# A change to a kernel

A Trainium2 kernel in raw Bass for eight cores. Each change is traced through the code before it is run; then its result is given, and at the end why.

## The inputs

From the reference program:

~~~python
kernel_name = 'mk_seq_preln_d1_jaxref_r8_b2f98b'
_drawn_inputs = setup_inputs
def setup_inputs(seed: int=0):
    np.random.seed(seed)
    _w = jnp.asarray
    def _L0_attn_setup():
        import jax, jax.numpy as jnp
        import numpy as np
        N_HEADS = 32
        ROPE_THETA = 10000.0
        def _rope_cos_sin(sl, head_dim, dtype):
            inv_freq = 1.0 / ROPE_THETA ** (jnp.arange(0, head_dim, 2, dtype=jnp.float32) / head_dim)
            pos = jnp.arange(sl, dtype=jnp.float32)
            freqs = pos[:, None] * inv_freq[None, :]
            emb = jnp.concatenate([freqs, freqs], axis=-1)
            return (jnp.cos(emb).astype(dtype), jnp.sin(emb).astype(dtype))
        def _rotate_half(x):
            h = x.shape[-1] // 2
            return jnp.concatenate([-x[..., h:], x[..., :h]], axis=-1)
        key = jax.random.key(seed)
        ks = jax.random.split(key, 5)
        bs, sl, hs = (2, 256, 512)
        scale = hs ** (-0.5)
        return {'hidden_states': jax.random.normal(ks[0], (bs, sl, hs), jnp.float32), 'wq': jax.random.normal(ks[1], (hs, hs), jnp.float32) * scale, 'wk': jax.random.normal(ks[2], (hs, hs), jnp.float32) * scale, 'wv': jax.random.normal(ks[3], (hs, hs), jnp.float32) * scale, 'wo': jax.random.normal(ks[4], (hs, hs), jnp.float32) * scale}
    _L0_attn_in = _L0_attn_setup()
    def _L0_ffn_setup():
        import jax, jax.numpy as jnp
        import numpy as np
        import math
        B, S, IN, OUT = (4, 256, 512, 512)
        E, R, K = (8, 64, 128)
        SCALE = 64.0 / 64.0
        MULTIPLIER = 1.0
        key = jax.random.key(seed)
        ks = jax.random.split(key, 6)
        return {'x': jax.random.normal(ks[0], (B, S, IN), jnp.float32), 'W_org': jax.random.normal(ks[1], (OUT, IN), jnp.float32) * 0.02, 'lora_down': jax.random.normal(ks[2], (E, IN, R), jnp.float32) * 0.02, 'lora_up': jax.random.normal(ks[3], (E, R, OUT), jnp.float32) * 0.02, 'lora_keys': jax.random.normal(ks[4], (E, K), jnp.float32), 'Wq': jax.random.normal(ks[5], (K, IN), jnp.float32) * 0.02}
    _L0_ffn_in = _L0_ffn_setup()
    _d = {'L0_attn_hidden_states': _L0_attn_in['hidden_states'], 'L0_attn_wq': _L0_attn_in['wq'], 'L0_attn_wk': _L0_attn_in['wk'], 'L0_attn_wv': _L0_attn_in['wv'], 'L0_attn_wo': _L0_attn_in['wo'], 'L0_ffn_W_org': _L0_ffn_in['W_org'], 'L0_ffn_lora_down': _L0_ffn_in['lora_down'], 'L0_ffn_lora_up': _L0_ffn_in['lora_up'], 'L0_ffn_lora_keys': _L0_ffn_in['lora_keys'], 'L0_ffn_Wq': _L0_ffn_in['Wq']}
    _x0 = _d['L0_attn_hidden_states']
    _d['L0_attn_hidden_states'] = jax.random.normal(jax.random.fold_in(jax.random.key(seed), 1), (2, 1024, 512), dtype=_x0.dtype)
    del _x0
    return _d
def setup_inputs(seed=0):
    import zlib
    import numpy as np
    out = dict(_drawn_inputs(seed))
    spreads = {}
    factors = {'L0_ffn_lora_keys': 23.6, 'L0_ffn_Wq': 27.221}
    for name, (base, spread) in spreads.items():
        noise = np.random.default_rng([zlib.crc32(name.encode()), seed]).standard_normal(out[name].shape)
        drawn = base * np.exp(spread * noise) if base else spread * noise
        out[name] = jnp.asarray(drawn.astype(out[name].dtype))
    for name, factor in factors.items():
        out[name] = (out[name] * factor).astype(out[name].dtype)
    return out
~~~

## The kernel

This version passes the check below. Parts that the changes do not touch are left out, as marked.

~~~python
from contextlib import ExitStack
import concourse.bass as bass
from concourse import mybir
ALU = mybir.AluOpType
ACT = mybir.ActivationFunctionType
AX = mybir.AxisListType
F32 = mybir.dt.float32
F32R = mybir.dt.float32r
BF16 = mybir.dt.bfloat16
P = 128
CORES = 8
HEADS = 32
THETA = 10000.0
EPS = 1e-5
EXPERTS, RANK, KEY = 8, 64, 128
EARLY_BLOCKS = {1: [(0, 0)], 2: [(0, 1)], 3: [(1, 0)], 4: [(1, 1)], 9: [(0, 2)], 10: [(1, 2)], 11: [(2, 0), (2, 1)]}
DMA = 16
# ... lines 18 to 20 left out
class Sizes:
    def __init__(s, seq, dim):
        s.S, s.D = seq, dim
        s.HD = dim // HEADS
        s.HALF = s.HD // 2
        s.DC = dim // P
        s.CT = 512
        s.NC = seq // s.CT
        s.TT = s.CT // P
# ... lines 30 to 35 left out
        s.ER = EXPERTS * RANK // P
# ... lines 37 to 41 left out
def exact_product(pe, out, a_hi, a_lo, b_hi, b_lo, first, last, **how):
    pe.matmul(out, a_hi, b_hi, start=first, stop=False, **how)
    pe.matmul(out, a_hi, b_lo, start=False, stop=False, **how)
    return pe.matmul(out, a_lo, b_hi, start=False, stop=last, **how)
NEWTON_STEPS = 4
def rsqrt_newton(dve, small, s_step, base, s_sqrt, roots):
# ... lines 48 to 53 left out
    dve.scalar_tensor_tensor(out=t, in0=t, scalar=0.25, in1=h, op0=ALU.mult, op1=ALU.add).then_inc(s_step, 1)
# ... lines 55 to 57 left out
class Stacks:
    def __init__(s, nc, z, sb, sem):
        s.z = z
        s.q = [sb(f"q_stack{n}", [P, z.NC, z.GH, z.CT], BF16) for n in range(2)]
        s.k = [sb(f"k_stack{n}", [P, z.NC, z.GH, z.CT], BF16) for n in range(2)]
# ... lines 63 to 65 left out
        s.parts = {n: nc.dram_tensor(f"{n}_parts", [z.NC * z.G, 3, 2, z.HALF, z.GH, z.CT], BF16,
                                     kind="Internal").ap() for n in "qk"}
    def third(s, sb):
        z = s.z
        s.q.append(sb("q_stack2", [P, z.NC, z.GH, z.CT], BF16))
        s.k.append(sb("k_stack2", [P, z.NC, z.GH, z.CT], BF16))
    def load(s, sp, g, tc):
# ... lines 73 to 75 left out
        for part, n in Q_RUNS:
            sp.dma_start(s.q[par][row:row + z.HD * n, tc].rearrange("p h t -> p (h t)"),
                         own_q[z.HD * part:z.HD * (part + n)]).then_inc(s.s_loaded[par][tc], DMA)
            row += z.HD * n
        row = 0
        for part, times in K_PARTS:
            src = own_k[z.HD * part:z.HD * (part + 1)].rearrange("(a p) t -> a p t", a=1)
            sp.dma_start(s.k[par][row:row + z.HD * times, tc].rearrange("p h t -> p (h t)"),
                         src.broadcast_to([times, z.HD, z.GH * z.CT])).then_inc(s.s_loaded[par][tc], DMA)
            row += z.HD * times
    def loaded(s, eng, g, tc):
        eng.wait_ge(s.s_loaded[g % RING][tc], DMA * STACK_LOADS * (g // RING + 1))
class RowMax:
    AHEAD = 11
    SPREAD = [0, 4, 7, 10, 12, 17, 21, 25, 29, 33, 36, 38, 40]
    def __init__(s, nc, z, c, stacks, sb, sem):
# ... lines 92 to 102 left out
        def tiles(qc):
            for qt in range(z.TT):
                for kc in range(qc + 1):
                    width = z.CT if kc < qc else (qt + 1) * P
                    n = z.CT // width
# ... lines 108 to 122 left out
        s.before = s.turn_at[0, z.NC - 1] + 1
# ... lines 124 to 132 left out
    def fill(s, pe, banks, lo, hi):
        z = s.z
        for k in range(lo, hi):
# ... lines 136 to 146 left out
            for j in range(heads):
                mm = pe.matmul(bank[:, j * width:(j + 1) * width], s.stacks.q[par][0:z.ROWS, qc, h0 + j, qt * P:(qt + 1) * P],
                               s.stacks.k[par][0:z.ROWS, kc, h0 + j, 0:width],
                               start=(j == 0), stop=(kc < qc), skip_group_check=True)
            if kc == qc:
                last_keys = bank[:, 0:heads * width].rearrange("p (h k) -> p h k", h=heads)[:, :, width - P:]
                after = s.c["causal"][:, :].rearrange("p (a k) -> p a k", a=1).broadcast_to([P, heads, P])
                mm = pe.matmul(last_keys, s.c["ident_b"][:, :], after, start=False, stop=True, skip_group_check=True)
            mm.then_inc(s.s_item, 1)
# ... lines 156 to 163 left out
    def take(s, dve, banks, lo, hi):
        z = s.z
        for k in range(lo, hi):
# ... lines 167 to 169 left out
            if kind == "turn":
                wait(dve, s.s_rows[what], DMA * g)
# ... lines 172 to 189 left out
    def load_rows(s, act, g, qc):
        act.wait_ge(s.s_taken, s.turn_at[g, qc] + 1)
        act.dma_start(s.stacks.q[g % RING][s.z.ROWS:s.z.ROWS + MP, qc], s.rows[qc][:, :]).then_inc(s.s_rows[qc], DMA)
class Values:
# ... lines 194 to 199 left out
    def copy(s, pool, g, chunk):
        z = s.z
        to = s.group[g % 2][:, chunk * z.TT:(chunk + 1) * z.TT, :, 0:z.HD]
        pool.tensor_copy(to.rearrange("p t h f -> p (t h) f"),
                         s.all[:, chunk, g].rearrange("p t (h f) -> p (t h) f", f=z.HD)).then_inc(s.s_group, 1)
    def residual(s):
        return s.all[:, :, :, :, :].rearrange("p c g t f -> p (c g t f)").rearrange("p (n d) -> p n d", n=s.z.KT)
class Finish:
    def __init__(s, nc, z, c, sb, sem):
        s.z, s.c = z, c
        s.LAST = z.G // 2 - 1
        s.raw = sb("out_raw", [P, z.NC, z.CT], F32)
# ... lines 212 to 235 left out
    def rows_out(s, sp, g):
        sp.wait_ge(s.s_raw, s.z.NC * (g + 1))
        sp.dma_start(s.bounce[g].rearrange("h r t -> (h r) t"),
                     s.raw[:, :, :].rearrange("p c t -> p (c t)")).then_inc(s.s_bounce, DMA)
    def sums_in(s, sp, g):
        z = s.z
        sp.wait_ge(s.s_bounce, DMA * (g + 1))
        wait(sp, s.s_back, DMA * g)
        sp.dma_start(s.sums[:, :], s.bounce[g][:, z.HD].rearrange("h (x y) -> h x y", x=P // z.GH)).then_inc(s.s_sums, DMA)
    def rows_in(s, sp, g):
        z, half = s.z, 64 * (g % 2)
        sp.wait_ge(s.s_bounce, DMA * (g + 1))
        wait(sp, s.s_div, g // 2)
        sp.dma_start(s.num[half:half + 64, :], s.bounce[g][:, 0:z.HD]).then_inc(s.s_num, DMA)
    def invert(s, dve, g):
        dve.wait_ge(s.s_sums, DMA * (g + 1))
        dve.reciprocal(s.sums[:, :], s.sums[:, :]).then_inc(s.s_inv, 1)
    def inverse_out(s, sp, g):
        sp.wait_ge(s.s_inv, g + 1)
        sp.dma_start(s.inverse[g].rearrange("h (x y) -> h x y", x=P // s.z.GH), s.sums[:, :]).then_inc(s.s_back, DMA)
    def inverse_in(s, sp, g):
        z, half = s.z, 64 * (g % 2)
        sp.wait_ge(s.s_back, DMA * (g + 1))
        one = s.inverse[g:g + 1].rearrange("a h t -> h a t").broadcast_to([z.GH, z.HD, z.S])
        sp.dma_start(s.inv[half:half + 64, :], one).then_inc(s.s_spread, DMA)
    def divide(s, eng, pair):
        eng.wait_ge(s.s_num, DMA * (2 * pair + 2))
        eng.wait_ge(s.s_spread, DMA * (2 * pair + 2))
        wait(eng, s.s_lo, pair)
        eng.tensor_tensor(s.attn[:, :], s.num[:, :], s.inv[:, :], ALU.mult).then_inc(s.s_div, 1)
    def upper(s, eng, copy, pair):
        eng.wait_ge(s.s_div, pair + 1)
        copy(s.hi[:, pair, :], s.attn[:, :]).then_inc(s.s_hi, 1)
# ... lines 269 to 271 left out
    def divide_first(s, dve):
        dve.wait_ge(s.s_num, DMA * (s.z.G - 1))
        dve.wait_ge(s.s_spread, DMA * (s.z.G - 1))
# ... lines 275 to 283 left out
    def turn_last(s, pe, chunk, bank):
        z = s.z
        pe.wait_ge(s.s_raw, z.NC * (z.G - 1) + chunk + 1)
        for t in range(z.TT):
            mm = pe.transpose(bank[:, t * P:(t + 1) * P], s.raw[:, chunk, t * P:(t + 1) * P], s.c["ident"][:, :])
        mm.then_inc(s.s_turned, 1)
# ... lines 290 to 299 left out
    def turn_back(s, pe, chunk, bank):
        pe.wait_ge(s.s_last, chunk + 1)
        for t in range(s.z.TT):
            mm = pe.matmul(bank[64:, t * P:(t + 1) * P], s.attn_last[:, t].rearrange("p h f -> p (h f)"), s.c["ident"][:, :],
                           start=True, stop=True)
        mm.then_inc(s.s_rows, 1)
    def cols(s, chunk):
        return slice(chunk * s.z.CT, (chunk + 1) * s.z.CT)
    def upper_last(s, eng, copy, chunk, bank):
        eng.wait_ge(s.s_rows, chunk + 1)
        copy(s.hi[64:, s.LAST, s.cols(chunk)], bank[64:, :]).then_inc(s.s_hi, 1)
    def lower_last(s, dve, chunk, bank):
        cols = s.cols(chunk)
        dve.wait_ge(s.s_hi, s.LAST + chunk + 2)
        dve.tensor_tensor(s.lo[64:, s.LAST, cols], bank[64:, :], s.hi[64:, s.LAST, cols].bitcast(F32),
                          ALU.subtract).then_inc(s.s_lo, 1)
def project_tile(pe, z, c, finish, bank, n, blocks):
    cols = slice(n * P, (n + 1) * P)
    for k in blocks:
        pe.wait_ge(finish.s_lo, k + 1 + (n // z.TT + 1 if k == finish.LAST else 0))
        mm = exact_product(pe, bank, finish.hi[:, k, cols], finish.lo[:, k, cols], c["wo_hi"][:, k], c["wo_lo"][:, k],
                           k == 0, k == finish.LAST, skip_group_check=True)
    return mm
def layer_kernel(nc, z, x, w_in, rope, w_o, w_org, down_t, up, keys_t, wq, out):
    with ExitStack() as keep:
        def sb(name, shape, dt):
            return keep.enter_context(nc.sbuf_tensor(name, shape, dt))
        def sem(name):
            return keep.enter_context(nc.semaphore(name))
        c = {
            "ident": sb("ident", [P, P], F32),
# ... lines 331 to 340 left out
        for name, blocks, width in (("wo", z.DC, z.D), ("down", z.ER, z.D), ("w_org", 1, z.D), ("up", z.ER, P),
                                    ("wq", 1, z.D), ("keys", 1, EXPERTS)):
            c[name] = sb(name, [P, blocks, width], F32)
        for name in ("wo", "down"):
# ... lines 345 to 348 left out
        pairs = [keep.enter_context(nc.psum_tensor(f"bank_pair{n}", [P, 2, z.CT], F32)) for n in range(2)]
        singles = [keep.enter_context(nc.psum_tensor(f"bank{n}", [P, z.CT], F32)) for n in range(4, 8)]
        attention_phase(nc, z, c, x, (w_o, down_t, w_org, up, wq, keys_t), stacks, row_max, values, finish, pairs, singles)
        banks = [pair[:, n] for pair in pairs for n in range(2)] + [bank[:, :] for bank in singles]
        ffn_phase(nc, z, c, values, finish, banks, out)
def project_phase(nc, z, c, x, w_in, rope, stacks, row_max, values):
    NU = z.NU
    QKC = 2 * z.D
    with ExitStack() as ctx:
        def sb(name, shape, dt):
            return ctx.enter_context(nc.sbuf_tensor(name, shape, dt))
        def sem(name):
            return ctx.enter_context(nc.semaphore(name))
# ... lines 362 to 364 left out
        parts = [sb(f"parts{n}", [P, 3, 2, z.CT], BF16) for n in range(2)]
# ... lines 366 to 368 left out
        xhi = sb("xhi", [P, z.NC, z.DC, z.CT], F32R)
        xlo = sb("xlo", [P, z.NC, z.DC, z.CT], F32R)
        table = sb("table", [P, z.NC, 2, z.CT], F32)
        prod = sb("prod", [P, 2, 4, z.CT], F32)
        rot = sb("rot", [P, 2, 2, z.CT], F32)
        rest = wraw[0][:, 0:2 * z.CT].rearrange("p (e t) -> p e t", e=2)
# ... lines 375 to 378 left out
        pu = ctx.enter_context(nc.psum_tensor("pu", [P, 2, 2, z.CT], F32))
        pv = ctx.enter_context(nc.psum_tensor("pv", [P, z.D], F32))
        spare = ctx.enter_context(nc.psum_tensor("spare_bank", [P, z.CT], F32))
# ... lines 382 to 406 left out
        SECTIONS = [slice(n * z.D, (n + 1) * z.D) for n in range(3)]
# ... lines 408 to 418 left out
        def store_part(eng, i, p, part):
# ... lines 420 to 422 left out
            for half in range(2):
                dst = to[g:g + z.GH, part, half].rearrange("g e h t -> g (e h) t")
                eng.dma_start(dst, parts[n % 3][:, part, half, :]).then_inc(s_put[n % 3], DMA)
        @block.sync
        def _(sp):
            def load_x(i):
                wait(sp, s_xn, z.TT * i)
                for t in range(z.TT):
                    row = i * z.CT + t * P
                    sp.dma_start(xin[:, t, :], x[row:row + P, :]).then_inc(s_x[t], DMA)
# ... lines 433 to 438 left out
            def load_first_stacks(g, tc):
# ... lines 440 to 442 left out
                for n in first:
                    sp.wait_ge(s_put[n % 3], 6 * DMA * (n // 3 + 1))
                stacks.load(sp, g, tc)
            load_x(0)
            for n, cols in enumerate(SECTIONS):
                for k in range(z.DC):
                    sp.dma_start(wraw[k][:, cols], w_in[k * P:(k + 1) * P, cols]).then_inc(s_wraw[n], DMA)
                if n < z.NC:
                    sp.dma_start(table[:, n], rope[n]).then_inc(s_table[n], DMA)
# ... lines 452 to 462 left out
            for n in range(NU * z.NC - 3, NU * z.NC):
                sp.wait_ge(s_put[n % 3], 6 * DMA * (n // 3 + 1))
        def split_rest(eng, n, k):
            cols = SECTIONS[n]
            eng.wait_ge(s_whi, n * z.DC + k + 1)
            eng.tensor_tensor(wlo[:, k, cols], wraw[k][:, cols], whi[:, k, cols].bitcast(F32), ALU.subtract).then_inc(s_wlo[n], 1)
# ... lines 469 to 476 left out
        def _(pool):
            pool.memset(c["ident"][:, :], 0.0).then_inc(s_setup, 1)
# ... lines 479 to 481 left out
            for m in (c["ident"], c["ident_b"]):
# ... lines 483 to 486 left out
            def rotate(i):
                for u in range(NU):
# ... lines 489 to 495 left out
                    pool.tensor_tensor(ro[:, 1], pr[:, 2], pr[:, 3], ALU.add).then_inc(s_rot, 1)
# ... lines 497 to 523 left out
            for chunk in range(z.NC):
                pool.wait_ge(s_vout, z.TT * (chunk + 1))
                values.copy(pool, 0, chunk)
        @block.scalar
        def _(act):
# ... lines 529 to 531 left out
            def upper(i, t):
                act.wait_ge(s_tr, z.TT * i + t + 1)
                act.copy(x_tile(xhi, i, t), turned(i, t)).then_inc(s_xhi, 1)
            def part1(i, u):
                n = NU * i + u
                wait(act, s_put[n % 3], 6 * DMA * (n // 3))
# ... lines 538 to 541 left out
                act.copy(parts[n % 3][:, 0], rot[:, n % 2]).then_inc(s_p1, 1)
            def part2(i, u):
                act.wait_ge(s_rest, NU * i + u + 1)
                act.copy(parts[(NU * i + u) % 3][:, 1], rest[:, :, :]).then_inc(s_p2, 1)
# ... lines 546 to 548 left out
            def store_v(n):
                act.wait_ge(s_v, n + 1)
                act.copy(values.all[:, n // z.TT, :, n % z.TT, :], v_bank(n).rearrange("p (g f) -> p g f", g=z.G)).then_inc(s_vout, 1)
            def whole_hi(n, blocks=range(z.DC)):
                act.wait_ge(s_wraw[n], DMA * z.DC)
                for k in blocks:
                    act.copy(whi[:, k, SECTIONS[n]], wraw[k][:, SECTIONS[n]]).then_inc(s_whi, 1)
# ... lines 556 to 583 left out
        def _(dve):
            def ln_stats(i):
                base = LN_STEPS * i
                for t in range(z.TT):
                    dve.wait_ge(s_x[t], DMA * (i + 1))
# ... lines 589 to 595 left out
                dve.tensor_scalar(small[:, 0], mv[:, :, 1], EPS, None, ALU.add).then_inc(s_ln, 1)
# ... lines 597 to 617 left out
            def units(i, first=0):
                dve.wait_ge(s_table[i], DMA)
# ... lines 620 to 639 left out
            dve.wait_ge(s_table[0], DMA)
# ... lines 641 to 647 left out
        def _(pe):
            pe.wait_ge(c["s_const"], 3)
            def transpose(i, t):
                pe.wait_ge(s_xn, z.TT * i + t + 1)
                wait(pe, s_xlo, i * (z.TT + t - 1))
                for k in range(z.DC):
                    mm = pe.transpose(turned(i, t)[:, k, :], xn[:, t, k * P:(k + 1) * P], c["ident"][:, :])
                mm.then_inc(s_tr, 1)
            def first_half_unit(out, col):
# ... lines 657 to 663 left out
                for k in range(z.DC):
                    mm = pe.matmul(out, whi[:, k, col], xlo[:, 0, k], start=False, stop=(k == z.DC - 1))
                return mm
            def unit(i, p):
                n, u = NU * i + p, ORDER[i][p]
                wait(pe, s_prod, 2 * n - 2)
                for half in range(2):
                    col = slice(u * 2 * P + half * P, u * 2 * P + (half + 1) * P)
                    if n == 0 and half == 0:
                        mm = first_half_unit(pu[:, 0, 0, :], col)
                        continue
                    for k in range(z.DC):
                        if i == 0 and half == 0 and u % z.SG == 0:
                            pe.wait_ge(s_wlo[u // z.SG], k + 1)
                        mm = exact_product(pe, pu[:, p % 2, half, :], whi[:, k, col], wlo[:, k, col],
                                           xhi[:, i, k], xlo[:, i, k], k == 0, k == z.DC - 1)
                mm.then_inc(s_unit, 1)
            def project_v(n, k):
# ... lines 682 to 688 left out
                mm = exact_product(pe, v_bank(n), x_tile(xhi, i, t)[:, k], x_tile(xlo, i, t)[:, k],
                                   whi[:, k, QKC:], wlo[:, k, QKC:], k == 0, k == z.DC - 1)
                if k == z.DC - 1:
                    mm.then_inc(s_v, 1)
# ... lines 693 to 716 left out
def attention_phase(nc, z, c, x, weights, stacks, row_max, values, finish, st, singles):
# ... lines 718 to 721 left out
    WEIGHTS = ("wo", "down", "w_org", "up", "wq", "keys")
# ... lines 723 to 725 left out
    with ExitStack() as ctx:
        def sb(name, shape, dt):
            return ctx.enter_context(nc.sbuf_tensor(name, shape, dt))
        def sem(name):
            return ctx.enter_context(nc.semaphore(name))
        qs, ks = stacks.q, stacks.k
        probs = [sb(f"probs{n}", [P, z.GH, z.CT], F32) for n in range(RING)]
# ... lines 733 to 742 left out
        pieces = [(n, k) for n in ("wo", "down") for k in range(z.DC)]
# ... lines 744 to 746 left out
        def evacuate(eng, copy, g, qc):
            eng.wait_ge(s_pv, NS * g + (z.TT if qc == 0 else NS))
            wait(eng, finish.s_bounce, DMA * g)
            copy(finish.raw[:, qc, :], po[:, :]).then_inc(finish.s_raw, 1)
        @block.sync
        def _(sp):
# ... lines 753 to 756 left out
            def load_residual():
                sp.wait_ge(values.s_group, z.NC * z.G)
                sp.dma_start(values.residual(), x.rearrange("(t p) d -> p t d", p=P)).then_inc(c["s_residual"], DMA)
            for g in range(z.G):
# ... lines 761 to 764 left out
                if g == 0:
                    sp.wait_ge(row_max.s_rows[1], DMA)
                    for name, src in zip(WEIGHTS, weights):
                        sp.dma_start(c[name][:, :, :], src.rearrange("(a p) n -> p a n", p=P)).then_inc(c["s_weights"], DMA)
# ... lines 769 to 787 left out
        def _(pool):
# ... lines 789 to 799 left out
            for g in range(z.G):
                pair = (g - 4) // 2
                for step in range(NS):
                    if step in MASKED:
                        mask(g, step)
                    if step == 3 and g + 1 < z.G:
                        wait(pool, s_pv, NS * g)
                        for chunk in range(z.NC):
                            values.copy(pool, g + 1, chunk)
# ... lines 809 to 816 left out
        def _(act):
            def exps(g, step, pair):
                n = NS * g + step
                w = z.CT - q0(step)
# ... lines 821 to 824 left out
            for g in range(z.G):
                pair = (g - 4) // 2
                for step in range(NS):
                    if step == z.TT + LAG and g < z.G - 1:
                        evacuate(act, act.copy, g, 0)
                    exps(g, step, 0)
                    if step == LAG and 0 < g < z.G - 1:
                        evacuate(act, act.copy, g - 1, 1)
# ... lines 833 to 835 left out
                    if step == 5 and g % 2 == 0 and 0 <= pair < PAIRS_AHEAD:
                        finish.upper(act, act.copy, pair)
                    if step == 3 and g in SPLIT:
                        act.wait_ge(c["s_weights"], DMA * len(WEIGHTS))
                        for name, k in SPLIT[g]:
                            act.copy(c[name + "_hi"][:, k], c[name][:, k]).then_inc(s_hi, 1)
            evacuate(act, act.copy, z.G - 1, 1)
# ... lines 843 to 862 left out
        def _(pe):
            def scores(g, step, pair):
                n = NS * g + step
                qc, kb = STEPS[step]
                if kb == 0 and pair == 0:
                    pe.wait_ge(row_max.s_rows[qc], DMA * (g + 1))
                wait(pe, s_exp, 2 * n + pair - 1)
                for h in (2 * pair, 2 * pair + 1):
                    mm = pe.matmul(st[pair][:, h % 2, 0:z.CT - q0(step)],
                                   ks[g % RING][0:z.ROWS + MP, kb // z.TT, h, kb % z.TT * P:(kb % z.TT + 1) * P],
                                   qs[g % RING][0:z.ROWS + MP, qc, h, q0(step):], start=True, stop=True)
                mm.then_inc(s_qk, 1)
            def weigh(g, step):
# ... lines 876 to 884 left out
                for h in range(z.GH):
                    mm = pe.matmul(po[32 * h:32 * h + 32, q0(step):], vg[g % 2][:, kb, h, :],
                                   probs[step % RING][:, h, 0:z.CT - q0(step)],
                                   start=(kb == 0), stop=(kb == z.TT * (qc + 1) - 1))
                mm.then_inc(s_pv, 1)
# ... lines 890 to 893 left out
                    finish.turn_back(pe, 0, turned)
                for n, k in EARLY_BLOCKS.get(step, ()):
                    if k == 0:
                        pe.wait_ge(row_max.s_taken, len(row_max.items))
                        if early[n] is turned:
                            pe.wait_ge(finish.s_lo, finish.LAST + 2)
                    project_tile(pe, z, c, finish, early[n][:, :], n, [k])
            pe.wait_ge(values.s_ones, 2)
            pe.wait_ge(stacks.s_ones, 2)
            for g in range(z.G):
                for step in range(NS):
                    lo, hi = row_max.slot(g, step)
                    a, d = lo + (hi - lo + 3) // 4, hi - (hi - lo) // 4
                    if g == 2 and step == 0:
                        pe.wait_ge(stacks.s_ones, 3)
                    scores(g, step, 0)
                    row_max.fill(pe, max_banks, lo, a)
                    scores(g, step, 1)
                    row_max.fill(pe, max_banks, a, d)
                    if step >= LAG:
                        weigh(g, step - LAG)
                    elif g > 0:
                        weigh(g - 1, NS - LAG + step)
                    row_max.fill(pe, max_banks, d, hi)
                    if g == z.G - 1:
                        fill_up(step)
            for step in range(NS - LAG, NS):
                weigh(z.G - 1, step)
def ffn_phase(nc, z, c, values, finish, bank, out):
    ER = z.ER
    NT = z.KT
    BT = z.TT
    BATCHES = [range(0, BT), range(BT, BT + 2), range(BT + 2, NT)]
    LATE = NT - 2
    HALVES = [slice(n * z.CT, (n + 1) * z.CT) for n in range(z.NC)]
    with ExitStack() as ctx:
        def sb(name, shape, dt):
            return ctx.enter_context(nc.sbuf_tensor(name, shape, dt))
        def sem(name):
            return ctx.enter_context(nc.semaphore(name))
        def halves(name, shape):
            return sb(name + "_hi", shape, F32R), sb(name + "_lo", shape, F32R)
        res = values.residual()
        up_hi, up_lo = halves("up_scaled", [P, ER, P])
        wf_hi, wf_lo = halves("w_ffn", [P, z.DC, P])
        xt_hi, xt_lo = halves("x2t", [P, z.DC, z.S])
        xn, ot, w_t = c["wo"], c["down"][:, 0:z.NC, :], c["down"][:, z.NC, :]
        stats = sb("stats2", [P, NT, 6], F32)
        mv = sb("mv2", [P, NT, 2], F32)
        small = sb("small2", [P, 4, NT], F32)
        tile_sums = sb("tile_sums", [P, z.DC, LATE + 1], F32)
        total = sb("token_sums", [P, z.DC], F32)
        gate_w = sb("gate_weights", [P, z.DC, EXPERTS], F32)
        neg_max = sb("neg_max", [1, 1], F32)
        exps = sb("gate_exps", [1, EXPERTS + 1], F32)
        ones = sb("ones", [P, P], F32)
        ones_column = ones[:, 0:1]
        inverse = sb("gate_inverse", [P, 1], F32)
        coeff = sb("coeff", [P, ER], F32)
        py = [bank[n] for n in (7, 5, 6, 4, 2, 3, 0, 1)]
        turned = bank[0]
        turns = [bank[n].rearrange("p (k t) -> p k t", k=z.DC) for n in (5, 6, 4, 7)]
        pm = bank[7][:, 0:z.DC * EXPERTS]
        pout = bank[2:4]
        psum, scores, spread = bank[1][:, P:P + z.DC], bank[1][0:1, P + 8:P + 8 + EXPERTS], bank[1][:, P + 16:P + 17 + EXPERTS]
        pd = bank[0]
        pw = [bank[n][:, 0:P] for n in (1, 5, 6, 7)]
        s_ones = sem("ones_set")
        s_y = sem("attn_projected")
        s_res = sem("residual_added")
        s_ln = sem("ln2_steps")
        s_sqrt = sem("sqrt2_ready")
        s_xn = sem("xn2_ready")
        s_tr = sem("transposed2")
        s_xhi = sem("x2t_hi_ready")
        s_xlo = sem("x2t_lo_ready")
        s_part = sem("tile_summed")
        s_gate = sem("gate_pe")
        s_gv = sem("gate_vector")
        s_ge = sem("gate_exp")
        s_uhi = sem("up_hi_ready")
        s_ulo = sem("up_lo_ready")
        s_eff = sem("delta_weight_ready")
        s_sum = sem("w_ffn_summed")
        s_turned = sem("w_ffn_block_transposed")
        s_whi = sem("w_ffn_hi_ready")
        s_wlo = sem("w_ffn_lo_ready")
        s_final = sem("out_chunk_in_psum")
        s_o = [sem(f"out_chunk_ready{n}") for n in range(z.NC)]
        s_out = sem("out_stored")
# ... lines 984 to 990 stand in the diff
        def batch(q, b):
            return small[:, q, BATCHES[b][0]:BATCHES[b][-1] + 1]
        def row_tile(n):
            return res[:, n, :]
        @block.sync
        def _(sp):
            for n in range(z.NC):
                sp.wait_ge(s_o[n], 1)
                sp.dma_start(out[:, HALVES[n]], ot[:, n, :]).then_inc(s_out, DMA)
            sp.wait_ge(s_out, DMA * z.NC)
        @block.gpsimd
        def _(pool):
            pool.memset(ones[:, :], 1.0).then_inc(s_ones, 1)
        @block.scalar
        def _(act):
            def root(b):
                act.wait_ge(s_ln, LN_STEPS * b + 3)
                act.activation(batch(1, b), batch(0, b), ACT.Sqrt, scale=0.25).then_inc(s_sqrt, 1)
            def keep(n):
                act.wait_ge(s_tr, n + 1)
                act.copy(tile(xt_hi, n), turns[n % BT]).then_inc(s_xhi, 1)
            def sum_tokens(n):
                for k in range(z.DC):
                    ins = act.activation(tile(xt_lo, n)[:, k], turns[n % BT][:, k], ACT.Copy, accum_out=tile_sums[:, k, n:n + 1])
                ins.then_inc(s_part, 1)
            finish.upper_last(act, act.copy, 1, turned)
            root(0)
            for n in range(NT - 1):
                keep(n)
                if n in ROOT_AFTER:
                    root(ROOT_AFTER[n])
                if n < LATE:
                    sum_tokens(n)
                if n == LATE - 1:
                    act.wait_ge(s_ones, 1)
                    act.activation(neg_max[:, :], ones[0:1, 0:1], ACT.Exp).then_inc(s_ge, 1)
            act.wait_ge(s_gv, 4)
            act.activation(exps[:, 0:EXPERTS], scores, ACT.Exp, bias=neg_max[:, :],
                           accum_out=exps[:, EXPERTS:]).then_inc(s_ge, 1)
            keep(NT - 1)
            act.wait_ge(s_gv, 7)
            for k in range(ER):
                act.activation(up_hi[:, k], c["up"][:, k], ACT.Copy, scale=coeff[:, k:k + 1]).then_inc(s_uhi, 1)
            for k in range(z.DC):
                act.wait_ge(s_turned, k + 1)
                act.copy(wf_hi[:, k], pw[k]).then_inc(s_whi, 1)
            act.wait_ge(s_final, 2)
            act.copy(ot[:, 1, :], pout[1]).then_inc(s_o[1], 1)
        @block.vector
        def _(dve):
            def add(n):
                dve.wait_ge(s_y, n + 1)
                dve.tensor_tensor(row_tile(n), py[n], row_tile(n), ALU.add).then_inc(s_res, 1)
                dve.wait_ge(s_res, n + 1)
                ins = dve.bn_stats(stats[:, n, :], row_tile(n))
                if any(n == tiles[-1] for tiles in BATCHES):
                    ins.then_inc(s_ln, 1)
            def variance(b):
                dve.wait_ge(s_ln, LN_STEPS * b + 1)
                for n in BATCHES[b]:
                    ins = dve.bn_aggr(mv[:, n, :], stats[:, n, :])
                ins.then_inc(s_ln, 1)
                dve.wait_ge(s_ln, LN_STEPS * b + 2)
                dve.tensor_scalar(batch(0, b), mv[:, BATCHES[b][0]:BATCHES[b][-1] + 1, 1], EPS, None, ALU.add).then_inc(s_ln, 1)
            def inverse_deviation(b):
                rsqrt_newton(dve, [batch(q, b) for q in range(4)], s_ln, LN_STEPS * b + 3, s_sqrt, b + 1)
            def normalize(n):
                wait(dve, s_tr, n - BT + 1)
                dve.tensor_scalar(xn[:, n % BT, :], row_tile(n), mv[:, n, 0:1], small[:, 3, n:n + 1],
                                  ALU.subtract, ALU.mult).then_inc(s_xn, 1)
            def lower(n):
                dve.wait_ge(s_xhi, n + 1)
                if n < LATE:
                    dve.wait_ge(s_part, n + 1)
                dve.tensor_tensor(tile(xt_lo, n), turns[n % BT], tile(xt_hi, n).bitcast(F32),
                                  ALU.subtract).then_inc(s_xlo, 1)
            finish.divide_last(dve, 1, turned)
            dve.wait_ge(c["s_residual"], DMA)
            finish.lower_last(dve, 1, turned)
            add(0)
            for n in range(1, BT):
                add(n)
            dve.wait_ge(s_gate, 1)
            dve.tensor_scalar(gate_w[:, :, :].rearrange("p k e -> p (k e)"), pm, KEY ** -0.5 / z.S, None,
                              ALU.mult).then_inc(s_gv, 1)
            variance(0)
            inverse_deviation(0)
            for n in range(BT):
                normalize(n)
            add(BT)
            add(BT + 1)
            variance(1)
            lower(0)
            inverse_deviation(1)
            normalize(BT)
            normalize(BT + 1)
            lower(1)
            add(BT + 2)
            add(BT + 3)
            variance(2)
            lower(2)
            inverse_deviation(2)
            for n in range(LATE, NT):
                normalize(n)
            for n in range(3, LATE):
                lower(n)
            dve.wait_ge(s_gate, 2)
            dve.tensor_copy(tile_sums[:, :, LATE], psum).then_inc(s_gv, 1)
            dve.wait_ge(s_gv, 2)
            dve.wait_ge(s_part, LATE)
            dve.reduce_sum(total[:, :], tile_sums[:, :, :], AX.X).then_inc(s_gv, 1)
            dve.wait_ge(s_gate, 3)
            dve.wait_ge(s_ge, 1)
            dve.reduce_max(neg_max[:, :], scores, AX.X, negate=True).then_inc(s_gv, 1)
            dve.wait_ge(s_gate, 4)
            dve.reciprocal(inverse[:, :], spread[:, EXPERTS:]).then_inc(s_gv, 1)
            dve.wait_ge(s_gv, 5)
            for half in range(2):
                rows = slice(RANK * half, RANK * (half + 1))
                dve.tensor_scalar(coeff[rows, :], spread[rows, 0:EXPERTS].rearrange("p (k r) -> p k r", r=2)[:, :, half],
                                  inverse[rows, :], None, ALU.mult).then_inc(s_gv, 1)
            dve.wait_ge(s_gv, 7)
            for k in range(ER):
                dve.wait_ge(s_uhi, k + 1)
                dve.scalar_tensor_tensor(out=up_lo[:, k], in0=c["up"][:, k], scalar=coeff[:, k:k + 1],
                                         in1=up_hi[:, k].bitcast(F32), op0=ALU.mult, op1=ALU.subtract).then_inc(s_ulo, 1)
            for n in range(LATE, NT):
                lower(n)
# ... lines 1119 to 1125 stand in the diff
            dve.wait_ge(s_final, 1)
            dve.tensor_copy(ot[:, 0, :], pout[0]).then_inc(s_o[0], 1)
        @block.tensor
        def _(pe):
            down = (c["down_hi"], c["down_lo"])
            def project(n):
                early = [k for blocks in EARLY_BLOCKS.values() for tile, k in blocks if tile == n]
                blocks = range(len(early), z.DC)
                project_tile(pe, z, c, finish, py[n], n, blocks).then_inc(s_y, 1)
            def transpose(n):
                pe.wait_ge(s_xn, n + 1)
                wait(pe, s_xlo, n - BT + 1)
                for k in range(z.DC):
                    mm = pe.transpose(turns[n % BT][:, k, :], xn[:, n % BT, k * P:(k + 1) * P], c["ident"][:, :])
                mm.then_inc(s_tr, 1)
            def turn_residual(n):
                chunk, at = n // z.TT, n % z.TT * P
                pe.wait_ge(s_res, max(n, BT + 1) + 1)
                pe.matmul(pout[chunk][:, at:at + P], row_tile(n)[:, 0:P], c["ident"][:, :],
                          start=(at == 0), stop=False, skip_group_check=True)
            finish.turn_last(pe, 1, turned)
            project(0)
            finish.turn_back(pe, 1, turned)
            for n in range(1, BT):
                project(n)
            pe.wait_ge(s_ones, 1)
            pe.wait_ge(s_res, 1)
            for k in range(z.DC):
                mm = pe.matmul(pm[:, k * EXPERTS:(k + 1) * EXPERTS], c["wq"][:, 0, k * P:(k + 1) * P], c["keys"][:, 0, :],
                               start=(k == 0), stop=(k == z.DC - 1), skip_group_check=True)
            mm.then_inc(s_gate, 1)
            for n in range(BT, NT):
                project(n)
# ... lines 1159 to 1165 stand in the diff
                for k in range(z.DC):
                    mm = pe.matmul(psum[:, k:k + 1], xn[:, n % BT, k * P:(k + 1) * P], ones_column,
                                   start=(n == LATE and k == 0), stop=(n == NT - 1), skip_group_check=True)
            mm.then_inc(s_gate, 1)
            transpose(LATE)
            pe.wait_ge(s_gv, 3)
            for k in range(z.DC):
                mm = pe.matmul(scores, total[:, k:k + 1], gate_w[:, k], start=(k == 0), stop=(k == z.DC - 1))
            mm.then_inc(s_gate, 1)
# ... lines 1175 to 1185 stand in the diff
                pe.wait_ge(s_sum, k + 1)
                pe.transpose(pw[k], w_t[:, k * P:(k + 1) * P], c["ident"][:, :]).then_inc(s_turned, 1)
            for chunk, cols in enumerate(HALVES):
                for k in range(z.DC):
                    if chunk == 0:
                        pe.wait_ge(s_wlo, k + 1)
                    mm = exact_product(pe, pout[chunk], wf_hi[:, k], wf_lo[:, k], xt_hi[:, k, cols], xt_lo[:, k, cols],
                                       False, k == z.DC - 1, skip_group_check=True)
                mm.then_inc(s_final, 1)
def _rotation_tables(z):
    import numpy as np
    inv = (1.0 / np.float32(THETA) ** (np.arange(0, z.HD, 2, dtype=np.float32) / np.float32(z.HD))).astype(np.float32)
    angle = np.arange(z.S, dtype=np.float32)[:, None] * inv[None, :]
    both = np.stack([np.cos(angle), np.sin(angle)]).astype(np.float32)
    rows = np.tile(np.repeat(both.transpose(2, 0, 1), z.GH, axis=0), (4, 1, 1))
    return np.ascontiguousarray(rows.reshape(P, 2, z.NC, z.CT).transpose(2, 0, 1, 3))
def kernel(L0_attn_hidden_states, L0_attn_wq, L0_attn_wk, L0_attn_wv, L0_attn_wo, L0_ffn_W_org,
           L0_ffn_lora_down, L0_ffn_lora_up, L0_ffn_lora_keys, L0_ffn_Wq):
    import numpy as np
    import concourse.bacc as bacc
    from concourse.bass_utils import run_bass_kernel_spmd
    x = np.asarray(L0_attn_hidden_states)
    batches, seq, dim = x.shape
    z = Sizes(seq, dim)
    per_batch = CORES // batches
    def by_half(w):
        w = w.reshape(z.D, z.SG, 4, z.GH, 2, z.HALF)
        return w.transpose(0, 1, 4, 2, 5, 3).reshape(z.D, z.D)
    def core_arrays(core):
        batch, block = divmod(core, per_batch)
        order = np.roll(np.arange(dim), -block * P)
        own = order[:P]
        xb = x[batch][:, order]
        w_q, w_k, w_v = (np.asarray(w)[order] for w in (L0_attn_wq, L0_attn_wk, L0_attn_wv))
        arrays = {
            "x": xb,
            "w_in": np.concatenate([by_half(w_q), by_half(w_k), w_v], axis=1),
            "rope": _rotation_tables(z),
            "w_o": np.asarray(L0_attn_wo)[:, order],
            "w_org": np.asarray(L0_ffn_W_org)[own][:, order],
            "down_t": np.asarray(L0_ffn_lora_down).transpose(0, 2, 1).reshape(EXPERTS * RANK, dim)[:, order],
            "up": np.asarray(L0_ffn_lora_up).reshape(EXPERTS * RANK, dim)[:, own],
            "keys_t": np.asarray(L0_ffn_lora_keys).T,
            "wq": np.asarray(L0_ffn_Wq)[:, order],
        }
        return {"in_" + n: np.ascontiguousarray(a) for n, a in arrays.items()}
    in_maps = [core_arrays(core) for core in range(CORES)]
    nc = bacc.Bacc("TRN2", target_bir_lowering=False, num_devices=CORES, dynamic_dma_scratch_size=1024)
    args = [nc.dram_tensor(n, a.shape, mybir.dt.from_np(a.dtype), kind="ExternalInput").ap() for n, a in in_maps[0].items()]
    args.append(nc.dram_tensor("y", [P, seq], F32, kind="ExternalOutput").ap())
    layer_kernel(nc, z, *args)
    result = run_bass_kernel_spmd(nc, in_maps, core_ids=list(range(CORES)))
    columns = [r["y"].T for r in result.results]
    return np.stack([np.concatenate(columns[b * per_batch:(b + 1) * per_batch], axis=1) for b in range(batches)])
~~~

## The check

Each version is built for the chip and then run in the instruction-level simulator with its race detector on. The run must end, and the outputs must be finite and agree with the reference within bounds. A version can fail by a data race, a semaphore race, a deadlock, NaN or inf, wrong values, a read of memory that it has not written, or a refusal by the build. The simulator fills memory that was never written with NaN and refuses most reads of bytes that still belong to an earlier tile.

## Change 1, to the kernel above

~~~diff
--- before.py
+++ after.py
@@ -984,7 +984,7 @@
         LN_STEPS = 3 + NEWTON_STEPS
         TURNED_AFTER = [(), (0, 1, 2, 3), (), (4, 5)]
         ROOT_AFTER = {1: 1, BT: 2}
-        GATE_WAIT = 3
+        AHEAD_OF_SUMS = 6
         block = ctx.enter_context(nc.Block())
         def tile(t, n):
             return t[:, :, n * P:(n + 1) * P]
@@ -1119,7 +1119,7 @@
             dve.wait_ge(s_eff, 1)
             for k in range(z.DC):
                 cols = slice(k * P, (k + 1) * P)
-                dve.tensor_tensor(w_t[:, cols], pd[:, cols], c["w_org"][:, 0, cols], ALU.add).then_inc(s_sum, 1)
+                dve.tensor_copy(w_t[:, cols], pd[:, cols]).then_inc(s_sum, 1)
             for k in range(z.DC):
                 dve.wait_ge(s_whi, k + 1)
                 dve.tensor_tensor(wf_lo[:, k], pw[k], wf_hi[:, k].bitcast(F32), ALU.subtract).then_inc(s_wlo, 1)
@@ -1159,7 +1159,7 @@
                 pe.wait_ge(s_res, BT)
                 for turned_tile in TURNED_AFTER[n - BT]:
                     transpose(turned_tile)
-            for n in range(GATE_WAIT):
+            for n in range(AHEAD_OF_SUMS):
                 turn_residual(n)
             for n in range(LATE, NT):
                 pe.wait_ge(s_xn, n + 1)
@@ -1175,11 +1175,15 @@
             transpose(NT - 1)
             pe.wait_ge(s_ge, 2)
             pe.matmul(spread, ones[0:1, :], exps[:, :], start=True, stop=True).then_inc(s_gate, 1)
-            for n in range(GATE_WAIT, NT):
+            for n in range(AHEAD_OF_SUMS, NT):
                 turn_residual(n)
+            pe.matmul(pd, c["ident"][:, :], c["w_org"][:, 0, :], start=True, stop=False)
             for r in range(ER):
+                pe.wait_ge(s_uhi, r + 1)
+                pe.matmul(pd, up_hi[:, r], down[0][:, r], start=False, stop=False)
+                pe.matmul(pd, up_hi[:, r], down[1][:, r], start=False, stop=False)
                 pe.wait_ge(s_ulo, r + 1)
-                mm = exact_product(pe, pd, up_hi[:, r], up_lo[:, r], down[0][:, r], down[1][:, r], r == 0, r == ER - 1)
+                mm = pe.matmul(pd, up_lo[:, r], down[0][:, r], start=False, stop=(r == ER - 1))
             mm.then_inc(s_eff, 1)
             pe.wait_ge(s_xlo, NT)
             for k in range(z.DC):
~~~

### Trace

1. The hunks, in order.
 - Hunk 1: `GATE_WAIT = 3` becomes `AHEAD_OF_SUMS = 6`.
 - Hunk 2: DVE's `tensor_tensor(w_t, pd, c["w_org"], ALU.add)` becomes `tensor_copy(w_t, pd)`. It touches bank 0 and `c["down"][:, 2]`, and increments `s_sum`.
 - Hunk 3: `turn_residual` for tiles 0..5 instead of 0..2 goes before the token sums, into banks 2 and 3.
 - Hunk 4: the rest becomes `range(6, 8)`. A new fp32 matmul of `ident` with `w_org` opens bank 0. The product with `down` is written out, with a new PE wait on `s_uhi` before the `up_hi` products; the `s_ulo` wait moves before the `up_lo` product.

2. Name. `GATE_WAIT` stood in two loops in the tensor block, and both are changed. No other printed ffn line uses it. The new name is set in the same function, before the block.

3. Sizes: dim 512 and seq 1024 give DC = 4, CT = 512, NC = 2, TT = BT = 4, ER = 8*64/128 = 4. NT is 8 (eight row tiles of 128) and LATE is 6.

4. Moved `turn_residual(3)`, `(4)`, `(5)`. The wait is `pe.wait_ge(s_res, max(n, BT + 1) + 1)`: for n = 0..5 the value is 6, for n = 6 it is 7, for n = 7 it is 8. Could the move add a circular wait? Tile 0 already waited for 6 at this same place, so tiles 3..5 demand nothing beyond what n = 0 has met. DVE reaches `add(5)` after `normalize(0..3)`, whose largest transposition demand is `s_tr` >= 0, and after a root from ACT fed by `variance(0)`. PE does not stand in that path beyond `project(5)` and the gate matmuls, both issued earlier. No cycle arises.

5. Banks for those tiles. Tile 3 goes to `pout[0]`, bank 2, columns 384..511, start False. Tile 4 goes to `pout[1]`, bank 3, columns 0..127, start True. Tile 5 goes to bank 3, columns 128..255, start False. Bank 3 was `py[5]`, which DVE reads in `add(5)`; that add raises `s_res` to 6, the awaited value. Bank 2 was `py[4]`, read by `add(4)`, sooner. So no reader is left in either bank.

6. Does a PE write between the new place and the final products disturb bank 3? The sums, scores and spread are in bank 1; `turns` uses 5, 6, 4, 7; `pd` is bank 0; `pw` is 1, 5, 6, 7. Nothing starts in bank 3 after tile 4. Tile 4's `first_mm` clears bits of bank 3 only, as the Trainium skill's PSUM page says the zero region is the one bank. Tiles 5, 6, 7 find their columns' bits clear and overwrite. The final `exact_product(..., False, ...)` adds, as before. Bank 2 gets one start at n = 0, then n = 1, 2, 3.

7. Source bytes: `row_tile(4)` and `row_tile(5)` are written by `add(4)` and `add(5)`, whose completion is `s_res` 5 and 6. `bn_stats` and `normalize` only read them. No write of `res` follows an add.

8. New matmul `pe.matmul(pd, c["ident"], c["w_org"][:, 0, :], start=True, stop=False)`. Operands: stationary fp32 [128, 128], moving fp32 [128, 512], output 512 fp32 columns, exactly one bank. That fits the 128x512 moving limit. The result is ident.T @ w_org = w_org, in the layout DVE formerly added.

9. It has no wait of its own, whereas the former first write to `pd` waited on `s_ulo` >= 1. Who used bank 0 last? `py[6]` is bank 0: PE writes in `project(6)`, DVE reads in `add(6)`, completion `s_res` = 7. Just before the new matmul stands `turn_residual(7)`, waiting for `s_res` >= 8, so `add(6)` is complete. Earlier use of bank 0 as `turned` by `upper_last` (ACT) and `lower_last` (DVE) precedes `project(0)`'s successors through `s_hi` and `s_lo`: `project(4..7)` need `s_lo` of chunk 1, which follows `s_hi`. Nobody else touches bank 0 until DVE's copy after `s_eff`. No collision.

10. Is `w_org` in SBUF for PE? All six weights share `c["s_weights"]`; ACT waits `DMA * len(WEIGHTS)` = 96 before making the split weights, and PE's path to `wo_hi` follows such a split. PE already reads `wq` and `keys` of the same group, queued after `w_org`, much earlier in this phase. An earlier DVE read of `w_org` is gone, and it was only a read. The aliases of dead weights are `xn` on `wo`, and `ot` and `w_t` on `down`; none lies on `w_org`. The bytes are intact.

11. The product loop, r = 0: wait `s_uhi` >= 1, then up_hi*down_hi and up_hi*down_lo, wait `s_ulo` >= 1, then up_lo*down_hi. r = 3: waits of 4 and 4, stop on the last. ACT gives `s_uhi` four increments, one per k, so r + 1 identifies block r in one ordered queue. DVE also waits on it, and two waiters do not disturb a semaphore that nobody clears. The terms equal those of `exact_product`.

12. Could `down_lo` now be read too early, since `s_ulo` no longer precedes its first read? `s_uhi` >= 1 follows ACT's wait `s_gv` >= 7, which is DVE's coefficient work, the last DVE work before `up_lo`. So PE has the same DVE history behind it, short of `up_lo` itself, which is still awaited separately. Closed.

13. Accumulation: the fp32 matmul sets bits on all 512 columns of all four quadrants, so the later start=False products add. Mixing fp32 and float32r in one bank is what `pout` does. The group covers one identical region from start to stop, and the writes between are none, so a group check has nothing split to refuse.

14. Cycle check: PE waits for `s_uhi`; ACT needs `s_tr` = 8 for `keep(7)` and `s_gv` = 7. `transpose(NT - 1)` and the spread matmul (`s_gate` 4) precede this on PE. DVE then reaches 7. No loop.

15. DVE copy: fp32 PSUM to fp32 SBUF, legal, four slices, `s_sum` 1..4 as before. PE transposes into banks 1, 5, 6, 7 while DVE reads bank 0, so they stay apart. Values: `w_org` enters first and the small delta is added in fp32, differing only in rounding.

16. Weighing: no fault follows from any step. The riskiest new access is the unguarded start=True write to bank 0, closed by `pe.wait_ge(s_res, max(n, BT + 1) + 1)` at n = 7. The forecast is that the version passes.

Verdict before the run: it passes the check (chance of passing: 93 in 100).

### Result

The version passed the check. It also gave the right result on a Trainium2 chip.

## Why change 1 passed

A near version failed with a data race:

~~~text
PsumBankConflict: PSUM bank conflict (core 0): Activation READ(bank_pair0) and the earlier DVE READ(bank_pair0) both use PSUM bank 0, partitions 0-31, and nothing orders them: the earlier instruction is DVE instruction #534 and engine Activation is only synchronized with DVE instructions through #530.
Prior Instruction I-5102 : DVE TensorCopy out=[dt.float32@down_set+1280:[[2048, 128], [1, 128]]] in=[dt.float32@bank_pair0_set+256:[[1024, 128], [1, 128]]]  update:S[w_ffn_even_blocks_copied]++1
[cut]
~~~

From that version to this one (the hunks that bear on the fault; 4 others are left out):

~~~diff
--- before.py
+++ after.py
@@ -1035,13 +1032,9 @@
             for k in range(ER):
                 act.activation(up_hi[:, k], c["up"][:, k], ACT.Copy, scale=coeff[:, k:k + 1]).then_inc(s_uhi, 1)
-            act.wait_ge(s_eff, 1)
-            for k in range(1, z.DC, 2):
-                cols = slice(k * P, (k + 1) * P)
-                act.copy(w_t[:, cols], pd[:, cols]).then_inc(s_sum_odd, 1)
             for k in range(z.DC):
                 act.wait_ge(s_turned, k + 1)
                 act.copy(wf_hi[:, k], pw[k]).then_inc(s_whi, 1)
             act.wait_ge(s_final, 2)
-            act.copy(ot[:, 1, z.CT // 2:], pout[1][:, z.CT // 2:]).then_inc(s_o[2], 1)
+            act.copy(ot[:, 1, :], pout[1]).then_inc(s_o[1], 1)
         @block.vector
         def _(dve):
@@ -1125,5 +1118,5 @@
                 lower(n)
             dve.wait_ge(s_eff, 1)
-            for k in range(0, z.DC, 2):
+            for k in range(z.DC):
                 cols = slice(k * P, (k + 1) * P)
                 dve.tensor_copy(w_t[:, cols], pd[:, cols]).then_inc(s_sum, 1)
~~~

Bank 0 (`pd`) is the tight place. The new `w_org` matmul opens it with `start=True` and has no wait of its own. `turn_residual(7)`, just before it on PE, waits for `s_res` >= 8, so `add(6)`, the DVE read of `py[6]` in the same bank, has completed.

After `s_eff`, only DVE reads `pd`, in one queue: `for k in range(z.DC)` with `dve.tensor_copy(w_t[:, cols], pd[:, cols])`. ACT's PSUM reads after that are `pw[k]`, in banks 1, 5, 6 and 7, after `s_turned`, and `pout[1]`, in bank 3, after `s_final`.

The near version split that evacuation. DVE took blocks 0 and 2, and ACT took 1 and 3 through `act.copy(w_t[:, cols], pd[:, cols])`, both released by the same `s_eff`. The message names a DVE TensorCopy at `bank_pair0_set+256`, block k = 2, against an Activation read of bank 0. The ACT block, 1 or 3, is not named in the printed part.

The deciding rule is in the message and in the Trainium skill's PSUM page: two engines may not be in one bank and quadrant unordered, reads against reads and disjoint columns included. The page measures such a pair on trn2 as a collision error with mostly wrong reads. The near version on a chip: not run.

The trace in hindsight. The forecast was right. Step 9 decided it, with step 15 for the evacuation: `add(6)` ends at `s_res` 7, and `turn_residual(7)` demands 8.

Step 9 is false in "precedes `project(0)`'s successors": `project(1)` to `project(3)` wait only for `s_lo` 4 + 1 = 5, and the wait for 6, which covers chunk 1, begins at `project(4)`. The bank 0 conclusion stands, since `project(4)` waits for 6 at its last block, before `project(6)` first writes bank 0; the wait for 6 in `project(6)` itself comes only at k = 3, after its first writes.

Steps 10 and 12 rest partly on left-out lines: the values of `SPLIT`, and Pool's work on the `wo` and `down` halves. The simulator pass settles these for its rules, and the chip gave the right result. The other counts recompute: gate 4, `s_gv` 7, weights 96, tile 3 at column 384.

To carry over. When a change moves the opening of a PSUM accumulation ahead of its old wait, or divides a bank's evacuation, list every engine that touches that bank and find the completed semaphore between each pair. Disjoint columns and read-only access do not excuse two engines.
